# A change to a kernel

A Trainium2 kernel in raw Bass. Each change is traced through the code before it is run; then its result is given, and at the end why.

## The inputs

From the reference program:

~~~python
kernel_name = 'mk_adaln_attn_ffn_d2_seqx_r8_2a09cc'
~~~

The reference program's inputs, by name, type and shape:

~~~text
x: float32 [32, 32, 256]
itok_B_1_198: int32 [32]
itok_B_0_7: int32 [32]
cond_1: float32 [32, 1]
itok_Bx257_0_4111: int32 [32, 257]
itok_B_37_3939: int32 [32]
L0_cond_weights: float32 [200, 32, 32]
L0_attn_ln_g: float32 [256]
L0_attn_ln_b: float32 [256]
L0_attn_Wq: float32 [256, 256]
L0_attn_bq: float32 [256]
L0_attn_Wk: float32 [256, 256]
L0_attn_bk: float32 [256]
L0_attn_Wv: float32 [256, 256]
L0_attn_bv: float32 [256]
L0_attn_Wo: float32 [256, 256]
L0_attn_bo: float32 [256]
L0_cond2_Wg: float32 [256, 1024]
L0_cond2_Wu: float32 [256, 1024]
L0_cond2_Wd: float32 [1024, 256]
L0_cond2_Ag: float32 [8, 256, 16]
L0_cond2_Bg: float32 [8, 16, 1024]
L0_cond2_Au: float32 [8, 256, 16]
L0_cond2_Bu: float32 [8, 16, 1024]
L0_cond2_Ad: float32 [8, 1024, 16]
L0_cond2_Bd: float32 [8, 16, 256]
L0_ffn_w_gate: float32 [1024, 256]
L0_ffn_w_up: float32 [1024, 256]
L0_ffn_w_down: float32 [256, 1024]
L1_cond_Wq: float32 [256, 256]
L1_cond_Wk: float32 [256, 256]
L1_cond_Wv: float32 [256, 256]
L1_cond_Wo: float32 [256, 256]
L1_attn_Wq: float32 [256, 256]
L1_attn_Wk: float32 [256, 256]
L1_attn_Wv: float32 [256, 256]
L1_attn_Wo: float32 [256, 256]
L1_attn_bank_weights: float32 [16, 4]
L1_attn_memories: float32 [4, 16, 16, 16]
L1_attn_memory_norms: float32 [4, 16, 16]
L1_cond2_Wq: float32 [256, 256]
L1_cond2_Wk: float32 [128, 256]
L1_cond2_Wv: float32 [128, 256]
L1_cond2_Wo: float32 [256, 256]
L1_cond2_q_norm_scale: float32 [32]
L1_cond2_k_norm_scale: float32 [32]
L1_cond2_k_blocks: float32 [4112, 4, 16, 32]
L1_cond2_v_blocks: float32 [4112, 4, 16, 32]
L1_ffn_Wr: float32 [16, 256]
L1_ffn_bias: float32 [16]
L1_ffn_Wg: float32 [16, 256, 128]
L1_ffn_Wu: float32 [16, 256, 128]
L1_ffn_Wd: float32 [16, 128, 256]
L1_ffn_sWg: float32 [256, 128]
L1_ffn_sWu: float32 [256, 128]
L1_ffn_sWd: float32 [128, 256]
~~~

## The kernel

This version passes the check below. Parts that the changes do not touch are left out, as marked.

~~~python
import itertools
from contextlib import ExitStack
import numpy as np
import concourse.bass as bass
from concourse import mybir
F32 = mybir.dt.float32
F32R = mybir.dt.float32r
I32 = mybir.dt.int32
U32 = mybir.dt.uint32
ALU = mybir.AluOpType
ACT = mybir.ActivationFunctionType
AXX = mybir.AxisListType.X
P = 128
B, S, D = 32, 32, 256
# ... lines 15 to 22 left out
NE = 16
GRP, PHD = 4, 32
# ... lines 25 to 27 left out
KVROWS = 16 * NSLOT * BLK
NGT = B + B * S // P
# ... lines 30 to 32 left out
MOE_W = 3 * D
LOW = 3
# ... lines 35 to 41 left out
def constants():
# ... lines 43 to 49 left out
    c["quad"] = (p[:, None] // 32 == np.arange(4)[None, :]).astype(np.float32)
# ... lines 51 to 64 left out
    c["quad16"] = c["quad"] / np.float32(16)
# ... lines 66 to 82 left out
def layout(i):
# ... lines 84 to 106 left out
    at, cols = {}, []
# ... lines 108 to 110 left out
        at[k] = (n, n + v.shape[1])
# ... lines 112 to 145 left out
    wq = i["L1_cond2_Wq"].reshape(GRP, 2, PHD, D).transpose(1, 0, 2, 3).reshape(D, D)
    wo = i["L1_cond2_Wo"].reshape(D, GRP, 2, PHD).transpose(0, 2, 1, 3).reshape(D, D)
# ... lines 148 to 151 left out
    kv = [i["L1_cond2_" + n].transpose(0, 2, 1, 3).reshape(KVROWS, GRP * PHD) for n in ("k_blocks", "v_blocks")]
    f["cache"] = np.concatenate(kv, axis=1)
# ... lines 154 to 160 left out
def program(nc, small_at, x_tok_d, x_feat_d, mix_table, small_d, ints_d, wA_d, wB_d, wF_d, wG_d, wL_d, wP_d,
            cache, wR_d, wE_d, out):
# ... lines 163 to 166 left out
    with ExitStack() as ctx:
        sems = {}
        def sem(name):
            if name not in sems:
                sems[name] = ctx.enter_context(nc.semaphore(name))
            return sems[name]
# ... lines 173 to 179 left out
        wmid = sb("wmid", max(wA_d.shape[1] + wB_d.shape[1] + wL_d.shape[1], 6272))
        wmid_at = nc.sbuf_base - 4 * wmid.shape[1]
# ... lines 182 to 187 left out
        ps = ctx.enter_context(nc.psum_tensor("ps", [P, 8, 512], F32))
        def const(name):
            a, b = small_at[name]
            return small[:, a:b]
        def cut(t, at, n):
            return t[:, at:at + n]
        ident = const("ident")
# ... lines 195 to 208 left out
        at = [0]
# ... lines 210 to 243 left out
        blank = cut(wmid, 5504, ROW)
# ... lines 245 to 263 left out
        class Attention:
            def __init__(self, inp, w_at, in_ready, load, biased, out_to):
                self.inp, self.in_ready, self.load, self.biased, self.out_to = inp, in_ready, load, biased, out_to
                w = cut(wmid, w_at, 2048).rearrange("p (m c o) -> p m c o", m=4, c=KC)
# ... lines 268 to 383 left out
            def vector(self, dve):
                s = self.s
                def keep_values(i):
# ... lines 387 to 390 left out
                    bv = const("bv").rearrange("p (h a d) -> p h a d", h=8, a=2)
# ... lines 392 to 400 left out
                def up_to_exponent(g):
# ... lines 402 to 408 left out
                    nc.vector.scalar_tensor_tensor(o, ps[:, 0:4, (g % 2) * P:(g % 2 + 1) * P], scale,
                                                   const("causal").rearrange("p (b x) -> p b x", b=4),
# ... lines 411 to 424 left out
                def keep_projection(n):
                    for c in range(KC):
# ... lines 427 to 429 left out
                        if self.biased:
                            if c == 0 and n == 0:
                                dve.wait_ge(sem("ld_x_feat"), 16)
                            nc.vector.scalar_tensor_tensor(to, got, const("bo")[:, c:c + 1], to,
# ... lines 434 to 458 left out
            def scalar(self, act):
                s = self.s
                def keep_queries(q):
                    self.wait(act, "q_done", q + 1)
                    got = ps[:, Q_BANK_ATT, :].rearrange("p (c t) -> p c t", c=KC)
                    if self.biased:
                        for c in range(KC):
                            nc.scalar.activation(qT[:, c, q * D:(q + 1) * D], got[:, c, :], ACT.Identity,
                                                 bias=const("bq")[:, c:c + 1]).then_inc(s("q_kept"), 1)
                    else:
                        nc.scalar.activation(qT[:, :, q * D:(q + 1) * D], got, ACT.Identity).then_inc(s("q_kept"), 1)
                def keep_keys(q):
                    self.wait(act, "k_done", q + 1)
                    got = ps[:, K_BANK, :].rearrange("p (c t) -> p c t", c=KC)
                    for a in range(2):
                        par = const("parity")[:, a:a + 1]
                        if self.biased:
                            for c in range(KC):
                                nc.scalar.activation(kpar[:, c, a, q * D:(q + 1) * D], got[:, c, :], ACT.Identity,
                                                     bias=const("bk_parity")[:, 2 * c + a:2 * c + a + 1],
# ... lines 479 to 487 left out
                def place(g):
# ... lines 489 to 491 left out
                    for j in range(3):
                        q = slice(32 * j, 32 * j + 32)
# ... lines 494 to 531 left out
            def gpsimd(self, pool):
                s = self.s
                def shift(g):
                    sc = scor[:, g % 4, :].rearrange("p (h k) -> p h k", h=NH)
                    self.wait(pool, "max_done", g + 1)
                    nc.gpsimd.tensor_tensor(sc, sc, amax[:, g, :].unsqueeze(2).to_broadcast([P, NH, S]),
                                            ALU.subtract).then_inc(s("shifted"), 1)
                def normalize(g):
                    pr = prob[g % 3].rearrange("p (h k) -> p h k", h=NH)
                    self.wait(pool, "rec_done", g + 1)
                    nc.gpsimd.tensor_tensor(pr, pr, arec[:, g, :].unsqueeze(2).to_broadcast([P, NH, S]),
                                            ALU.mult).then_inc(s("normed"), 1)
                def place_last(g):
                    q = slice(96, 128)
# ... lines 546 to 563 left out
        class Gated:
# ... lines 565 to 600 left out
            def tensor(self, pe):
# ... lines 602 to 632 left out
                def down(i):
# ... lines 634 to 640 left out
                    cols = [(self.acc(n, oc), slice(oc * P, (oc + 1) * P), not self.lora) for oc in range(KC)]
                    if self.lora:
                        cols.append((ps[:, 2, :], slice(D, D + P), True))
# ... lines 644 to 668 left out
            def x_split_vector(self, dve, n):
                s = self.s
                h = slice(n * HALF, (n + 1) * HALF)
# ... lines 672 to 675 left out
            def x_split_scalar(self, act, n):
                h = slice(n * HALF, (n + 1) * HALF)
# ... lines 678 to 692 left out
            def keep_adapters(self, dve, n):
                s = self.s
                self.wait(dve, "down_done", self.nj * (n + 1))
                nc.vector.tensor_tensor(zdown[:, :].rearrange("p (b t) -> p b t", t=S),
                                        ps[:, 2, :].rearrange("p (b t) -> p b t", t=S),
                                        admask[:, 16 * n:16 * n + 16].unsqueeze(2).to_broadcast([P, 16, S]),
                                        ALU.mult).then_inc(s("zd_ready"), 1)
            def vector(self, dve):
                s = self.s
                for n in range(2):
                    if n >= self.early:
                        self.x_split_vector(dve, n)
                    if self.lora:
                        for m in range(2):
                            self.wait(dve, "z_done", 2 * n + m + 1)
                            nc.vector.tensor_tensor(
                                zmid[2 * n + m].rearrange("p (b t) -> p b t", t=S),
                                ps[:, (0, 6)[n] + m, :].rearrange("p (b t) -> p b t", t=S),
                                admask[:, 16 * n:16 * n + 16].unsqueeze(2).to_broadcast([P, 16, S]),
# ... lines 712 to 836 left out
        def row(name, n=None):
            c = const(name)[0:B, :]
            return c if n is None else c[:, 0:n]
        def prep_steps(dve):
# ... lines 841 to 857 left out
            yield 8, lambda: tt(eq, ublk.unsqueeze(1).to_broadcast([B, NU, NKEY]),
                             row("unum").unsqueeze(2).to_broadcast([B, NU, NKEY]), ALU.is_equal)
            yield 8, lambda: tt(eq, eq, tw.unsqueeze(2).to_broadcast([B, NU, NKEY]), ALU.mult)
# ... lines 861 to 871 left out
            for k, v in enumerate((wlo, whi, wval)):
                yield 1, lambda k=k, v=v: tt(spread[:, k], v.unsqueeze(1).to_broadcast([B, B, NWR]),
                                          row("seqeq").unsqueeze(2).to_broadcast([B, B, NWR]), ALU.mult)
            yield 1, lambda: tt(last32, krow[:, P:NKEY].unsqueeze(1).to_broadcast([B, 4, S]),
                             row("seqmod").unsqueeze(2).to_broadcast([B, 4, S]), ALU.mult)
# ... lines 877 to 882 left out
            for i in range(0, NGT, WT):
                shape = [P, WT, B * NWR]
                keys = key_row[:, i:i + WT].unsqueeze(2).to_broadcast(shape)
                lo, hi, val = [writer[:, k].unsqueeze(1).to_broadcast(shape) for k in range(3)]
# ... lines 887 to 896 left out
            yield 1, lambda: ts(tokpos, ints[:, NT:2 * NT], const("tok"), None, ALU.add)
            a3, k3 = [x.rearrange("p (g f) -> p g f", g=NT) for x in (ang, angk)]
            yield 1, lambda: tt(a3, tokpos.unsqueeze(2).to_broadcast([P, NT, 16]),
                             const("inv").unsqueeze(1).to_broadcast([P, NT, 16]), ALU.mult)
# ... lines 901 to 912 left out
            bw, own = const("bw_all"), const("bw_own")
# ... lines 914 to 947 left out
        pairs = cut(wmid, 4096 + 1024, NH // 2 * 32).rearrange("p (i e) -> p i e", i=NH // 2)
        lin_wq = cut(wmid, 4096, 512).rearrange("p (c o) -> p c o", c=KC)
        lin_wo = cut(wmid, 4096 + 512, 512).rearrange("p (c o) -> p c o", c=KC)
        nrc = cut(wmid, 4096 + 1024 + NH // 2 * 32, KC * NBANK * NH).rearrange("p (c m) -> p c m", c=KC)
# ... lines 952 to 976 left out
        def lin_tensor(pe):
# ... lines 978 to 985 left out
            def repeat(n, k):
# ... lines 987 to 992 left out
                q = slice(32 * r, 32 * r + 32)
                nc.tensor.matmul(ps[:, REP_BANK[k % 3], :], const("token")[q, :], sig[q, c, n * HALF:(n + 1) * HALF],
                                 start=True, stop=True).then_inc(sem("lin_repeated"), 1)
            def spread(n, x):
# ... lines 997 to 1003 left out
                for i in range(2):
                    for q in range(2):
                        rows, r = slice(64 * q + 32 * c, 64 * q + 32 * c + 32), 2 * (x % 2) + i
                        mm = nc.tensor.matmul(ps[:, 2 * (x % 2) + q, i * QT:(i + 1) * QT], const("sel")[rows, r * P:(r + 1) * P],
# ... lines 1008 to 1051 left out
        def lin_coef(dve):
# ... lines 1053 to 1055 left out
            nc.vector.tensor_reduce(cactive, const("norm_all"), AXX, ALU.add).then_inc(sem("lin_coef"), 1)
# ... lines 1057 to 1092 left out
                                        sig4[:, 4 * c + r, n * HALF:(n + 1) * HALF].rearrange("p (q t) -> p q t", q=2),
                                        ALU.mult).then_inc(sem("lin_scaled"), 1)
            def keep_projection(n):
                for c in range(KC):
                    dve.wait_ge(sem("lin_proj"), 2 * n + c + 1)
                    to = xT[:, c, n * HALF:(n + 1) * HALF]
                    nc.vector.tensor_tensor(to, ps[:, PROJ_BANK[n][c], :], to, ALU.add).then_inc(sem("lin_out"), 1)
            shares(0)
            for u in range(4):
                scaled(u)
                if u == 1:
                    lin_sigma(dve, 1, 0)
            scaled(4)
            scaled(5)
            lin_sigma(dve, 1, 1)
            scaled(6)
            scaled(7)
            shares(1)
            keep_projection(0)
            for u in range(8, 16):
                scaled(u)
            keep_projection(1)
        def lin_coef_scalar(act):
            nc.scalar.activation(rms[:, 8:12], rms[:, 8:12], ACT.Exp).then_inc(sem("lin_coef_exp"), 1)
            nc.scalar.activation(rms[:, 3:4], rms[:, 3:4], ACT.Exp).then_inc(sem("lin_coef_exp"), 1)
        def lin_first_scalar(act, c):
            act.wait_ge(sem("lin_neg"), c + 1)
            nc.scalar.activation(expo[:, c, :], neg[:, c, :], ACT.Exp).then_inc(sem("lin_exp"), 1)
        def lin_scalar(act):
            def keep_repeat(n, k):
                act.wait_ge(sem("lin_repeated"), 8 * n + k + 1)
                nc.scalar.activation(sig4[:, k, n * HALF:(n + 1) * HALF], ps[:, REP_BANK[k % 3], :], ACT.Copy)\
                    .then_inc(sem("lin_rep"), 1)
            def exponent(c):
                act.wait_ge(sem("lin_q"), 2 + c + 1)
                nc.scalar.activation(neg[:, c, :], ps[:, Q_BANK[1][c], :], ACT.Relu, scale=-1.0).then_inc(sem("lin_neg"), 1)
                act.wait_ge(sem("lin_neg"), 2 + c + 1)
                nc.scalar.activation(expo[:, c, :], neg[:, c, :], ACT.Exp, scale=-1.0).then_inc(sem("lin_exp"), 1)
            def keep_memories(n):
                for c in range(KC):
                    act.wait_ge(sem("lin_mem"), 2 * n + c + 1)
                    nc.scalar.activation(comb[:, c, n * HALF:(n + 1) * HALF], ps[:, MEM_BANK[n][c], :],
                                         ACT.Copy).then_inc(sem("lin_comb"), 1)
            for k in range(4):
                keep_repeat(0, k)
            exponent(0)
            for k in range(4, 8):
                keep_repeat(0, k)
            exponent(1)
            for k in range(3):
                keep_repeat(1, k)
            keep_memories(0)
            for k in range(3, 8):
                keep_repeat(1, k)
            keep_memories(1)
        qmask = cut(work, 0, 8192).rearrange("p (b g h t) -> p b g h t", b=B, g=GRP, h=2)
        newkv = cut(work, 8192, 2048).rearrange("p (g f) -> p g f", g=NT)
        kTs = [cut(work, a, 640).rearrange("p (b j) -> p b j", b=4) for a in (10240, 8192)]
        kv = cut(wbig, 0, NGT * 256).rearrange("p (i f) -> p i f", i=NGT)
        raw_k = cut(wmid, 5120, 1024).rearrange("p (g k f) -> p g k f", g=NT, k=GRP)
        sqr_k = cut(wmid, 1024, 1024).rearrange("p (g k f) -> p g k f", g=NT, k=GRP)
        qtok = cut(wmid, 3072, 2048).rearrange("p (g f) -> p g f", g=NT)
        raw_q = cut(work, 0, 2048).rearrange("p (g k f) -> p g k f", g=NT, k=8)
        sqr_q = cut(work, 2048, 2048).rearrange("p (g k f) -> p g k f", g=NT, k=8)
        turns_q = cut(work, 4096, 2048).rearrange("p (m g k f) -> p m g k f", m=4, g=4, k=8)
        turns_k = cut(work, 6144, 1024).rearrange("p (m g k f) -> p m g k f", m=4, g=4, k=GRP)
        tables = cut(wmid, 0, 1024).rearrange("p (u m g f) -> p u m g f", u=2, m=4, g=NT)
# ... lines 1160 to 1166 stand in the diff
        token_r = split_buf("token_rows", wbig_at, page_free + B // 4 * NKEY, P)
        assert page_free + B // 4 * NKEY + P <= wbig.shape[1]
        pst = small_buf(B * 6).rearrange("p (b x) -> p b x", b=B)
        oT = cut(wmid, 3072, 2048).rearrange("p (h t) -> p h t", h=2)
        cT = cut(work, 0, 2048).rearrange("p (c t) -> p c t", c=KC)
        page_w = cut(wpage, 0, 1024).rearrange("p (c o) -> p c o", c=KC)
        page_wo = cut(wpage, 1024, KC * (D + NE)).rearrange("p (c o) -> p c o", c=KC)
        wo_turned = cut(wmid, 2048, 512).rearrange("p (c k) -> p c k", c=KC)
        LOGIT_BANK = 6
        gsc = small_buf(KC * PHD).rearrange("p (a f) -> p a f", a=2)
        KIND = dict(q=(0, 8, raw_q, sqr_q, turns_q), k=(1, GRP, raw_k, sqr_k, turns_k))
        KV_AT, Q_AT = 0, 4
        def half_of(name, n):
            u, heads, raw, sqr, turns = KIND[name]
            g = slice(4 * n, 4 * n + 4)
            ms = rms[:, 0:64] if name == "q" else rms[:, 64:96]
            ms = ms.rearrange("p (g k) -> p g k", g=NT)[:, g, :]
            if name == "q":
                o = qtok[:, g, :].rearrange("p g (k f) -> p g k f", k=8)
            else:
                o = newkv[:, g, 0:P].rearrange("p g (k f) -> p g k f", k=GRP)
            return heads, raw[:, g], sqr[:, g], turns, ms, o, tables[:, u, :, g, :]
        def make_tables(dve):
            nc.vector.tensor_scalar(gsc[:, 0, :], const("qscale"), 1.0, None, ALU.add).then_inc(sem("page_table"), 1)
            nc.vector.tensor_scalar(gsc[:, 1, :], const("kscale"), 1.0, None, ALU.add).then_inc(sem("page_table"), 1)
            dve.wait_ge(sem("page_table"), 2)
            dve.wait_ge(sem("rope_ready"), 2)
            for u in (1, 0):
                for m, (w, at) in enumerate(((cosb, 0), (sinb, 16), (cosb, 16), (sinb, 0))):
                    nc.vector.tensor_tensor(tables[:, u, m], w, gsc[:, u:u + 1, at:at + 16].to_broadcast([P, NT, 16]),
                                            ALU.mult).then_inc(sem("page_table"), 1)
        def make_masks(dve):
            for q in range(B // 4):
                nc.vector.scalar_tensor_tensor(masks[:, q, :], const("jstep"), thr[:, q:q + 1], const("band"),
                                               ALU.subtract, ALU.min).then_inc(sem("page_table"), 1)
        def rotate(dve, name, n):
            heads, raw, sqr, turns, ms, o, tab = half_of(name, n)
            tt, i = nc.vector.tensor_tensor, n + (0 if name == "k" else 2)
            at = 7 * i
            dve.wait_ge(sem("page_raw"), i + 1)
            dve.wait_ge(sem("page_table"), 10 if name == "q" else 6)
            if n:
                dve.wait_ge(sem("page_rope"), at - 1)
            for m, f in enumerate((0, 16, 16, 0)):
                tt(turns[:, m], raw[:, :, :, f:f + 16], tab[:, m].unsqueeze(2).to_broadcast([P, 4, heads, 16]), ALU.mult)\
                    .then_inc(sem("page_rope"), 1)
            dve.wait_ge(sem("page_sqr"), i + 1)
            nc.vector.tensor_reduce(ms, sqr, AXX, ALU.add).then_inc(sem("page_ms"), 1)
            dve.wait_ge(sem("page_ms"), 2 * i + 1)
            nc.vector.tensor_scalar(ms, ms, 1.0 / PHD, 1e-6, ALU.mult, ALU.add).then_inc(sem("page_ms"), 1)
            dve.wait_ge(sem("page_rope"), at + 4)
            tt(o[:, :, :, 0:16], turns[:, 0], turns[:, 1], ALU.subtract).then_inc(sem("page_rope"), 1)
            tt(o[:, :, :, 16:32], turns[:, 2], turns[:, 3], ALU.add).then_inc(sem("page_rope"), 1)
            dve.wait_ge(sem("page_sqrt"), i + 1)
            nc.vector.reciprocal(ms, ms).then_inc(sem("page_rope"), 1)
            dve.wait_ge(sem("page_rope"), at + 7)
            tt(o, o, ms.unsqueeze(3).to_broadcast([P, 4, heads, PHD]), ALU.mult).then_inc(sem("page_rot"), 1)
        def page_tensor(pe):
            pe.wait_ge(sem("ld_wP"), 16)
            for at, cols in ((KV_AT, slice(2 * P, 4 * P)), (Q_AT, slice(0, 2 * P))):
                for g in range(NT):
                    if at == KV_AT and g % 4 == 0:
                        pe.wait_ge(sem("lin_out"), 2 + g // 2)
                    for k in range(KC):
                        mm = nc.tensor.matmul(ps[:, at + g // 2, (g % 2) * D:(g % 2 + 1) * D], xT[:, k, g * P:(g + 1) * P],
                                              page_w[:, k, cols], start=(k == 0), stop=(k == KC - 1))
                    if g % 4 == 3:
                        mm.then_inc(sem("page_proj"), 1)
            pe.wait_ge(sem("page_raw"), 4)
            for c in range(KC):
                for k in range(KC):
                    tr = nc.tensor.transpose(ps[:, 4, c * D + k * P:c * D + (k + 1) * P], page_wo[:, k, c * P:(c + 1) * P], ident)
            tr.then_inc(sem("fold_turned"), 1)
            pe.wait_ge(sem("fold_kept"), 1)
            for k in range(KC):
                for c in range(KC):
                    mm = nc.tensor.matmul(ps[:, 5, k * NE:(k + 1) * NE], wo_turned[:, c, k * P:(k + 1) * P],
                                          wrt[:, c * NE:(c + 1) * NE], start=(c == 0), stop=(c == KC - 1))
            mm.then_inc(sem("fold_done"), 1)
            for n in range(2):
                pe.wait_ge(sem("page_rot"), n + 3)
                pe.wait_ge(sem("page_v_raw"), 2)
                for hh in range(2):
                    for g in range(4 * n, 4 * n + 4):
                        tr = nc.tensor.transpose(ps[:, 2 * hh + n, (g % 4) * P:(g % 4 + 1) * P],
                                                 qtok[:, g, hh * P:(hh + 1) * P], ident)
                    tr.then_inc(sem("page_qt"), 1)
            pe.wait_ge(sem("page_qm"), 16)
            pe.wait_ge(sem("page_table"), 10 + B // 4)
            pe.wait_ge(sem("page_token"), 1)
            def keys(q4):
                pe.wait_ge(sem(f"overlay{q4 % 4}"), 16 * 5 * (q4 // 4 + 1))
                if q4:
                    pe.wait_ge(sem("page_kT"), 2 * q4)
                for j in range(4):
                    nc.tensor.transpose(ps[:, 0, j * P:(j + 1) * P], kv[:, 4 * q4 + j, 0:P], ident)
                nc.tensor.transpose(ps[:, 1, 0:P], kv[:, B + q4, 0:P], ident).then_inc(sem("page_k"), 1)
            def scores(b):
                pe.wait_ge(sem("page_kT"), 2 * (b // 4) + 2)
                if b >= 2:
                    pe.wait_ge(sem("page_exp"), 2 * b - 2)
                j = slice(32 * (b % 4), 32 * (b % 4) + 32)
                nc.tensor.matmul(ps[:, 2 + b % 2, 0:2 * NKEY].rearrange("p (a j) -> p a j", a=2), token_r[j, :],
                                 masks[j, b // 4, :].unsqueeze(1).to_broadcast([32, 2, NKEY]), start=True, stop=False)
                for a in range(2):
                    mm = nc.tensor.matmul(ps[:, 2 + b % 2, a * NKEY:(a + 1) * NKEY],
                                          qmask[:, b, 2 * a:2 * a + 2, :, :].rearrange("p g h t -> p (g h t)"),
                                          kTs[b // 4 % 2][:, b % 4, :], start=False, stop=(a == 1))
                mm.then_inc(sem("page_scores"), 1)
            def turn(b):
                pe.wait_ge(sem("page_norm"), 2 * (b + 1))
                if b >= 2:
                    pe.wait_ge(sem("page_pT"), b - 1)
                for a in range(2):
                    tr = nc.tensor.transpose(ps[:, 4 + b % 2, a * P:(a + 1) * P], pex[:, b % 3, a, 0:P], ident)
                tr.then_inc(sem("page_turned"), 1)
            def turn_last(q4):
                if q4:
                    pe.wait_ge(sem("page_lT"), q4)
                for a in range(2):
                    tr = nc.tensor.transpose(ps[:, 6, a * P:(a + 1) * P],
                                             plast[:, a, :, :].rearrange("p b j -> p (b j)"), ident)
                tr.then_inc(sem("page_lturned"), 1)
# ... lines 1290 to 1296 stand in the diff
                    for last in (True, False):
                        for g in range(GRP):
                            o = ps[32 * g:32 * g + 32, 7, 64 * j:64 * j + 64]
# ... lines 1300 to 1306 stand in the diff
                                                      start=False, stop=True)
                mm.then_inc(sem("page_pv"), 1)
            def logits(q4):
                pe.wait_ge(sem("page_o"), q4 + 1)
                for k in range(KC):
                    mm = nc.tensor.matmul(ps[:, LOGIT_BANK, D + q4 * NE:D + (q4 + 1) * NE], oT[:, k, q4 * P:(q4 + 1) * P],
                                          page_wo[:, k, D:D + NE], start=(k == 0), stop=(k == KC - 1))
                mm.then_inc(sem("route_logit"), 1)
            pe.wait_ge(sem("fold_kept"), 2)
            keys(0)
            scores(0)
            for b in range(B + 2):
                if b + 1 < B:
                    scores(b + 1)
                if 1 <= b <= B:
                    turn(b - 1)
                if b % 4 == 1 and b // 4 + 1 < B // 4:
                    keys(b // 4 + 1)
                if b >= 4 and b % 4 == 0:
                    turn_last(b // 4 - 1)
                if b >= 4 and b % 4 == 1:
                    values(b // 4 - 1)
                if b >= 4 and b % 4 == 3:
                    logits(b // 4 - 1)
            logits(B // 4 - 1)
        def page_vector(dve):
            tt = nc.vector.tensor_tensor
            for name in ("k", "q"):
                for n in range(2):
                    rotate(dve, name, n)
            for n in range(2):
                dve.wait_ge(sem("page_qt"), 2 * n + 1)
                for g in range(GRP):
                    nc.vector.tensor_scalar(qmask[:, 16 * n:16 * n + 16, g, 0, :],
                                            ps[:, n, :].rearrange("p (b t) -> p b t", t=S),
                                            const("quad16")[:, g:g + 1], None, ALU.mult).then_inc(sem("page_qm"), 1)
            def before(b):
                dve.wait_ge(sem("page_scores"), b + 1)
                nc.vector.tensor_reduce(pst[:, b, 0:2], ps[:, 2 + b % 2, 0:2 * NKEY].rearrange("p (a j) -> p a j", a=2),
                                        AXX, ALU.max, negate=True).then_inc(sem("page_max"), 1)
            def after(b):
                dve.wait_ge(sem("page_exp"), 2 * b + 2)
                nc.vector.reciprocal(pst[:, b, 4:6], pst[:, b, 2:4]).then_inc(sem("page_rec"), 1)
                dve.wait_ge(sem("page_rec"), b + 1)
                r = pst[:, b, 4:6].unsqueeze(2)
                if b % 4 == 0 and b:
                    dve.wait_ge(sem("page_lturned"), b // 4)
                x = pex[:, b % 3]
                tt(plast[:, :, b % 4, :], x[:, :, P:NKEY], r.to_broadcast([P, 2, S]), ALU.mult).then_inc(sem("page_norm"), 1)
                tt(x[:, :, 0:P], x[:, :, 0:P], r.to_broadcast([P, 2, P]), ALU.mult).then_inc(sem("page_norm"), 1)
            def keep(b):
                dve.wait_ge(sem("page_turned"), b + 1)
                if b % 4 == 0 and b:
                    dve.wait_ge(sem("page_pv"), b // 4)
                nc.vector.tensor_copy(pT[:, b % 4], ps[:, 4 + b % 2, 0:2 * P].rearrange("p (a q) -> p a q", a=2))\
                    .then_inc(sem("page_pT"), 1)
            for b in range(B + 2):
                if b < B:
                    before(b)
                if 1 <= b <= B:
                    after(b - 1)
                if b >= 2:
                    keep(b - 2)
        def page_scalar(act):
            def copies(name, n, bank, off):
                heads, raw, sqr, _, _, _, _ = half_of(name, n)
                got = ps[:, bank + 2 * n:bank + 2 * n + 2, :].rearrange("p b (g x) -> p (b g) x", g=2)
                i = n + (0 if name == "k" else 2)
# ... lines 1375 to 1397 left out
            act.wait_ge(sem("fold_done"), 1)
# ... lines 1399 to 1402 left out
            for n in range(2):
                act.wait_ge(sem("page_qt"), 2 * n + 2)
                for g in range(GRP):
                    nc.scalar.activation(qmask[:, 16 * n:16 * n + 16, g, 1, :],
                                         ps[:, 2 + n, :].rearrange("p (b t) -> p b t", t=S), ACT.Copy,
                                         scale=const("quad16")[:, g:g + 1]).then_inc(sem("page_qm"), 1)
            def keep_last(q4):
                act.wait_ge(sem("page_lturned"), q4 + 1)
                if q4 >= 2:
                    act.wait_ge(sem("page_pv"), q4 - 1)
                nc.scalar.activation(plastT[:, q4 % 2], ps[:, 6, 0:2 * P].rearrange("p (a q) -> p a q", a=2),
                                     ACT.Copy).then_inc(sem("page_lT"), 1)
            def keep_output(q4):
                act.wait_ge(sem("page_pv"), q4 + 1)
# ... lines 1417 to 1458 left out
        def after(n, t=work, top=[r0 + 704]):
            top[0] += n
            return cut(t, top[0] - n, n)
        both, place, own = [after(P).rearrange("p (g e) -> p g e", g=NT) for _ in range(3)]
        before = after(P)
        placef = after(2 * NT).rearrange("p (c g) -> p c g", c=2)
        ebase, dbase, n128, tiles, ahead, delta = [after(NE) for _ in range(6)]
# ... lines 1466 to 1469 left out
        homes = [(wmid, 2048 + MOE_W * k) for k in range(5)] + [(wbig, 8000 + MOE_W * k) for k in range(2)]
        homes += [(wbig, 12544 + MOE_W * k) for k in range(4)] + [(work, a + MOE_W * k) for a in (4096, 8704) for k in range(2)]
        w_over = [cut(t, a, MOE_W) for t, a in homes]
        w_low = cut(wbig, NGT * 256, LOW * MOE_W).rearrange("p (e f) -> p e f", e=LOW)
        w_high = cut(work, 11264, (NE + 1 - LOW) * MOE_W).rearrange("p (e f) -> p e f", e=NE + 1 - LOW)
# ... lines 1475 to 1479 left out
        runs = [after((4 + NT) * NE).rearrange("p (g e) -> p g e", e=NE) for _ in range(2)]
# ... lines 1481 to 1489 left out
        def route_tensor(pe):
# ... lines 1491 to 1502 left out
            def other_groups():
                pe.wait_ge(sem("route_step"), ROUTE_UPTO)
                upto_g = runs[1]
                nc.tensor.matmul(ps[:, 2, P:2 * P], const("ones"), upto_g[:, 3:3 + NT, :].rearrange("p g e -> p (g e)"),
                                 start=False, stop=True)
                nc.tensor.matmul(ps[:, 2, 2 * P:2 * P + NE], const("ones"), upto_g[:, 3 + NT, :], start=True, stop=True)\
# ... lines 1509 to 1525 left out
        def route_vector(dve):
            tt, ts = nc.vector.tensor_tensor, nc.vector.tensor_scalar
            bc = lambda a: a.unsqueeze(2).to_broadcast([P, NT, NE])
# ... lines 1529 to 1535 left out
            e16 = const("e16")
            for buf in runs:
                step_done(nc.vector.memset(buf[:, 0:4, :].rearrange("p g e -> p (g e)"), 0.0))
            step_done(ts(before, const("jnum")[:, 0:P], const("slot_at"), None, ALU.is_gt))
            step_done(ts(ebase, e16, float(P), None, ALU.mult))
            step_done(ts(dbase, e16, -float(P), float(P * (NE - 1)), ALU.mult, ALU.add))
            step_done(tt(pairs_lt, e16.unsqueeze(1).to_broadcast([P, NE, NE]), e16.unsqueeze(2).to_broadcast([P, NE, NE]), ALU.is_lt))
# ... lines 1543 to 1545 left out
            link(tt(logit, ps[:, LOGIT_BANK, D:D + P].rearrange("p (g e) -> p g e", g=NT),
                    const("rbias").unsqueeze(1).to_broadcast([P, NT, NE]), ALU.add))
# ... lines 1548 to 1552 left out
            step_done(tt(rst[:, :, 0:2], best[:, :, 0:2], best[:, :, 0:1].to_broadcast([P, NT, 2]), ALU.subtract))
# ... lines 1554 to 1558 left out
            e3 = e16.unsqueeze(1).to_broadcast([P, NT, NE])
# ... lines 1560 to 1577 left out
            over_experts = lambda a: a.unsqueeze(1).to_broadcast([P, NT, NE])
# ... lines 1579 to 1581 left out
            link(tt(steps7, n128.unsqueeze(2).to_broadcast([P, NE, 7]), e16[:, 1:8].unsqueeze(1).to_broadcast([P, NE, 7]),
                    ALU.is_gt))
            link(nc.vector.tensor_reduce(tiles, steps7, AXX, ALU.add))
            link(tt(pairs_lt, pairs_lt, tiles.unsqueeze(1).to_broadcast([P, NE, NE]), ALU.mult))
# ... lines 1586 to 1598 left out
        def over_vector(dve):
# ... lines 1600 to 1605 left out
            by_tile = lambda a: a.unsqueeze(1).to_broadcast([P, NOVER, NE])
            number = const("e16")[:, 0:NOVER].unsqueeze(2).to_broadcast([P, NOVER, NE])
# ... lines 1608 to 1611 left out
            link(tt(over_t, over_oh, by_tile(const("e16")), ALU.mult))
            link(nc.vector.tensor_reduce(jw, over_t, AXX, ALU.add))
            link(ts(jw, jw, float(P), const("slot_at"), ALU.mult, ALU.add))
# ... lines 1615 to 1617 left out
        def tile_w(t):
            return w_low[:, t, :] if t < LOW else w_high[:, t - LOW, :] if t < NE else w_over[t - NE]
        def experts_tensor(pe):
# ... lines 1621 to 1646 left out
            pe.wait_ge(sem("ld_wE_low"), 16)
# ... lines 1648 to 1661 left out
        def experts_vector(dve):
# ... lines 1663 to 1678 left out
            for q in range(5):
                if q < 4:
                    g = slice(2 * q, 2 * q + 2)
# ... lines 1682 to 1741 left out
        shared = w_high[:, NE - LOW, :]
        wguE, wdE = [shared[:, a:a + n * w].rearrange("p (k n) -> p k n", k=n) for a, n, w in ((0, 2 * KC, P), (2 * D, 1, D))]
        lora = {"first": [ag, au], "down_second": bd[:, 0, :]}
        state = {}
        def prep_vector(first):
            def run(dve, i):
                if "prep" not in state:
                    state["prep"] = prep_run(dve)
                state["prep"](PREP[first + i])
            return run
        def prep_tensor(pe, i):
            if i != SPREAD_UNIT:
                return
            pe.wait_ge(sem("prep_step"), N_SPREAD)
            nc.tensor.transpose(ps[:, 3, 0:B], krow[:, 0:P], ident[0:B, 0:B])
            nc.tensor.matmul(ps[:, 3, B:NGT], last32.rearrange("p q j -> p (q j)"), row("seqdiv"), start=True, stop=True)
            nc.tensor.matmul(ps[:, 3, 64:64 + 3 * B * NWR], row("ones"), spread.rearrange("p k b s -> p (k b s)"),
                             start=True, stop=True).then_inc(sem("prep_spread"), 1)
        def angles_scalar(act, i):
            if i != 15:
                return
            act.wait_ge(sem("prep_step"), N_PREP)
            nc.scalar.activation(sinb.rearrange("p g f -> p (g f)"), ang[:, :], ACT.Sin).then_inc(sem("rope_ready"), 1)
            nc.scalar.activation(cosb.rearrange("p g f -> p (g f)"), angc[:, :], ACT.Sin).then_inc(sem("rope_ready"), 1)
            lin_coef_scalar(act)
        def gather(dst, table, rows, bound=None):
            return nc.gpsimd.indirect_dma_start(
                dst, None, table, bass.IndirectOffsetOnAxis(ap=rows.bitcast(U32), axis=0),
                **({} if bound is None else {"bounds_check": bound, "oob_is_err": False}))
        def cached_rows(pool, i):
            if i == 0:
                pool.wait_ge(sem("ffn_z_done"), 4)
                pool.wait_ge(sem("prep_step"), N_SPREAD + 3)
            for t in range(i * B // UNITS, (i + 1) * B // UNITS):
                gather(kv[:, t, :], cache, key_rowi[:, t:t + 1]).then_inc(sem("cached"), 16)
        ffn_a = Gated([], xT, wguA, wdA, HID // P, ("att_out", 0), "ld_wF", ("att_pv_done", NT), ("att_pv_done", NT),
                      lora=lora, out_to=yT, extra_tensor=prep_tensor, extra_vector=prep_vector(0))
        ffn_b = Gated([ffn_a], yT, wguB, wdB, HID // P, ("ffn_out", 0), "ld_wG", ("ffn_up_done", 15), ("ffn_down_done", 15),
                      add=True, out_to=xT, extra_vector=prep_vector(UNITS), extra_scalar=angles_scalar, extra_gpsimd=cached_rows)
        ffn_a.following, ffn_b.early = ffn_b, 1
        moe = Gated([ffn_a, ffn_b], cT, wguE, wdE, 1, ("page_out", 0), "ld_wE", ("page_pv", B // 4), ("page_pv", B // 4),
                    add=True, out_to=xT, splits=(xs_e, gus_e, dns_e))
        block = ctx.enter_context(nc.Block())
        @block.sync
        def _(sp):
            sp.dma_start(ints[:, :], ints_d).then_inc(sem("ld_ints"), 16)
            sp.dma_start(x_tok.rearrange("p g f -> p (g f)"), x_tok_d).then_inc(sem("ld_x_tok"), 16)
            sp.dma_start(small[:, 0:n_early], small_d[:, 0:n_early]).then_inc(sem("ld_early"), 16)
            for pair in range(NT // 2):
                sp.wait_ge(sem(f"mix_gather{pair}"), 32)
                if pair == 1:
                    sp.dma_start(wmid[:, 0:2048], wA_d).then_inc(sem("ld_wA"), 16)
            sp.dma_start(small[:, n_early:], small_d[:, n_early:]).then_inc(sem("ld_small"), 16)
            sp.dma_start(xT.rearrange("p c t -> p (c t)"), x_feat_d).then_inc(sem("ld_x_feat"), 16)
            n = wF_d.shape[1]
            pieces = 3
            cuts = [n * i // pieces for i in range(pieces + 1)]
            for i in range(pieces):
                sp.wait_ge(sem("att_scores_done"), i + 1)
                sp.dma_start(wbig[:, cuts[i]:cuts[i + 1]], wF_d[:, cuts[i]:cuts[i + 1]]).then_inc(sem("ld_wF"), 16)
            sp.wait_ge(sem("att_scores_done"), 4)
            sp.dma_start(wbig[:, n:n + wG_d.shape[1]], wG_d).then_inc(sem("ld_wG"), 16)
            sp.dma_start(wmid[:, 2048:4096], wB_d).then_inc(sem("ld_late"), 16)
            sp.dma_start(wmid[:, 4096:4096 + wL_d.shape[1]], wL_d).then_inc(sem("ld_late"), 16)
            sp.dma_start(wrt[:, :], wR_d).then_inc(sem("ld_late"), 16)
            sp.wait_ge(sem("att_out"), ATT_TOTAL["out"])
            sp.dma_start(sorted_d.rearrange("(t p) f -> p t f", p=P),
                         blank.unsqueeze(1).to_broadcast([P, N_TILE, ROW])).then_inc(sem("sorted_blank"), 16)
            sp.wait_ge(sem("ffn_out"), 8)
# ... lines 1811 to 1824 stand in the diff
                sp.dma_start(x_tile[:, t, :], sorted_d.rearrange("(t p) f -> p t f", p=P)[:, t, :]).then_inc(sem(f"x_read{n}"), 16)
            sp.wait_ge(sem("route_place"), 3)
            sp.wait_ge(sem("ffn_out"), moe.count("out", 4))
            for j in range(NOVER):
                if j >= 3:
                    sp.wait_ge(sem(f"w_over{j % 3}"), 16 * (j // 3))
                row = nc.sync.value_load(over_w[0:1, j:j + 1], min_val=0, max_val=NE * P)
                sp.dma_start(w_over[j], wE_d[bass.ds(row, P), :]).then_inc(sem(f"w_over{j % 3}"), 16)
            sp.wait_ge(sem("y_sent0"), 16 * 16)
            sp.wait_ge(sem("y_sent1"), 16 * 15)
            for q in range(4):
                for c in range(2):
                    sp.dma_start(chosen[:, 2 * q:2 * q + 2, c, :],
                                 chosen_d.rearrange("(c g p) f -> c p g f", c=2, p=P)[c, :, 2 * q:2 * q + 2])\
                        .then_inc(sem(f"chosen{q}"), 16)
            for q in range(4):
                sp.wait_ge(sem("ffn_out"), moe.count("out", 4 + q + 1))
                sp.dma_start(out.rearrange("(c p) t -> p c t", p=P)[:, :, q * D:(q + 1) * D],
                             xT[:, :, q * D:(q + 1) * D]).then_inc(sem("stored"), 16)
            sp.wait_ge(sem("stored"), 64)
        @block.gpsimd
        def _(pool):
            pool.wait_ge(sem("mix_rows"), 1)
            for g in range(NT):
                gather(mix_w[:, g, :], mix_table, mix_rows[:, g:g + 1]).then_inc(sem(f"mix_gather{g // 2}"), 16)
            att_a.gpsimd(pool)
            ffn_a.gpsimd(pool)
            ffn_b.gpsimd(pool)
            pool.wait_ge(sem("ffn_down_done"), ffn_b.count("down_done", 16))
            nc.gpsimd.memset(vpar.rearrange("p g a h d -> p (g a h d)"), 0.0).then_inc(sem("zeroed"), 1)
            nc.gpsimd.memset(pdiag.rearrange("p r h q -> p (r h q)"), 0.0).then_inc(sem("zeroed"), 1)
            nc.gpsimd.tensor_copy(token_r, const("token")).then_inc(sem("page_token"), 1)
            pool.wait_ge(sem("cached"), 16 * B)
            att_b.gpsimd(pool)
# ... lines 1859 to 1883 stand in the diff
        def _(act):
            act.wait_ge(sem("masks"), 1)
            z = zeros.unsqueeze(1).to_broadcast([P, 8, 512])
            nc.scalar.activation(vpar.rearrange("p g a h d -> p g (a h d)"), z, ACT.Copy).then_inc(sem("zeroed"), 1)
            nc.scalar.activation(pdiag.rearrange("p r h q -> p (r h q)").rearrange("p (k x) -> p k x", k=8), z, ACT.Copy)\
                .then_inc(sem("zeroed"), 1)
            for h in range(2):
                act.wait_ge(sem("mix_var"), h + 1)
                nc.scalar.activation(rstd[:, 4 * h:4 * h + 4], rstd[:, 4 * h:4 * h + 4], ACT.Sqrt)\
                    .then_inc(sem("mix_sqrt"), 1)
            att_a.scalar(act)
            ffn_a.scalar(act)
            ffn_b.scalar(act)
            act.wait_ge(sem("ffn_down_done"), ffn_b.count("down_done", 16))
            att_b.scalar(act)
            lin_scalar(act)
            page_scalar(act)
            route_scalar(act)
            moe.scalar(act)
            experts_scalar(act)
        @block.vector
        def _(dve):
            nc.vector.memset(zeros, 0.0).then_inc(sem("masks"), 1)
            dve.wait_ge(sem("ld_ints"), 16)
            nc.vector.scalar_tensor_tensor(mix_rows, ints[:, 0:NT], 32.0, ints[:, ints_d.shape[1] - NT:ints_d.shape[1]],
                                           ALU.mult, ALU.add).then_inc(sem("mix_rows"), 1)
            dve.wait_ge(sem("ld_early"), 16)
            nc.vector.tensor_scalar(admask[:, :], ints[:, 2 * NT:2 * NT + B], const("adapter"), None, ALU.is_equal)\
                .then_inc(sem("masks"), 1)
            nc.vector.memset(blank[:, 0:D + 1], 0.0).then_inc(sem("masks"), 1)
            nc.vector.tensor_copy(blank[:, D + 1:ROW].bitcast(I32), no_token).then_inc(sem("masks"), 1)
            nc.vector.tensor_scalar(temps[:, :], const("temp"), 4.0, 0.25, ALU.min, ALU.mult).then_inc(sem("masks"), 1)
            def mix_moments(pair):
                dve.wait_ge(sem("mixed"), 2 * pair + 2)
                for g in (2 * pair, 2 * pair + 1):
                    nc.vector.bn_stats(stats[:, g, :], ps[:, pair, (g % 2) * D:(g % 2 + 1) * D]).then_inc(sem("mix_moments"), 1)
                for g in (2 * pair, 2 * pair + 1):
                    dve.wait_ge(sem("mix_moments"), 4 * pair + g % 2 + 1)
                    nc.vector.bn_aggr(meanvar[:, g, :], stats[:, g, :]).then_inc(sem("mix_moments"), 1)
            def mix_normalize(h):
                q = slice(4 * h, 4 * h + 4)
                dve.wait_ge(sem("mix_moments"), 8 * h + 8)
                nc.vector.tensor_scalar(rstd[:, q], meanvar[:, q, 1], 1e-5, None, ALU.add).then_inc(sem("mix_var"), 1)
                dve.wait_ge(sem("mix_sqrt"), h + 1)
                nc.vector.reciprocal(rstd[:, q], rstd[:, q]).then_inc(sem("mix_rstd"), 1)
                dve.wait_ge(sem("mix_rstd"), h + 1)
                for g in range(4 * h, 4 * h + 4):
                    nc.vector.tensor_scalar(xn_tok[:, g, :], ps[:, g // 2, (g % 2) * D:(g % 2 + 1) * D],
                                            meanvar[:, g, 0:1], rstd[:, g:g + 1], ALU.subtract, ALU.mult)\
                        .then_inc(sem("mix_norm"), 1)
            def mix_affine(h):
                for c in range(KC):
                    dve.wait_ge(sem("mix_turned"), 2 * h + c + 1)
                    nc.vector.tensor_scalar(xnT[:, c, h * HALF:(h + 1) * HALF], ps[:, 4 + 2 * c + h, :],
                                            const("ln_g")[:, c:c + 1], const("ln_b")[:, c:c + 1], ALU.mult, ALU.add)\
                        .then_inc(sem("mix_out"), 1)
            mix_moments(0)
            mix_moments(1)
            mix_normalize(0)
            mix_moments(2)
            mix_affine(0)
            mix_moments(3)
            mix_normalize(1)
            mix_affine(1)
            att_a.vector(dve)
            dve.wait_ge(sem("masks"), 5)
            ffn_a.vector(dve)
# ... lines 1951 to 1960 left out
        def _(pe):
            pe.wait_ge(sem("ld_x_tok"), 16)
            def mix(g):
                pe.wait_ge(sem(f"mix_gather{g // 2}"), 32)
                for j in range(4):
                    q = slice(32 * j, 32 * j + 32)
# ... lines 1967 to 2006 left out
~~~

## The check

Each version is built for the chip and then run in the instruction-level simulator with its race detector on. The run must end, and the outputs must be finite and agree with the reference within bounds. A version can fail by a data race, a semaphore race, a deadlock, NaN or inf, wrong values, a read of memory that it has not written, or a refusal by the build. The simulator fills memory that was never written with NaN and refuses most reads of bytes that still belong to an earlier tile.

## Change 1, to the kernel above

~~~diff
--- before.py
+++ after.py
@@ -1160,7 +1160,6 @@
         pT = cut(wmid, 0, 1024).rearrange("p (b a q) -> p b a q", b=4, a=2)
         plast = cut(wmid, 1024, 256).rearrange("p (a b j) -> p a b j", a=2, b=4)
         plastT = cut(wmid, 1280, 512).rearrange("p (r a q) -> p r a q", r=2, a=2)
-        vlast = cut(wmid, 1792, 1024).rearrange("p (r b f) -> p r b f", r=2, b=4)
         pex = cut(wmid, 5120, 960).rearrange("p (r a j) -> p r a j", r=3, a=2)
         page_free = MOE_COLS + wP_d.shape[1]
         masks = split_buf("masks", wbig_at, page_free, B // 4 * NKEY).rearrange("p (q j) -> p q j", q=B // 4)
@@ -1290,7 +1289,6 @@
             def values(q4):
                 pe.wait_ge(sem("page_lT"), q4 + 1)
                 pe.wait_ge(sem("page_pT"), 4 * q4 + 4)
-                pe.wait_ge(sem("page_vlast"), q4 + 1)
                 if q4:
                     pe.wait_ge(sem("page_o"), q4)
                 for j in range(4):
@@ -1300,7 +1298,8 @@
                             q = slice((g % 2) * 64, (g % 2) * 64 + 64)
                             v = slice(32 * g, 32 * g + 32)
                             if last:
-                                nc.tensor.matmul(o, vlast[:, q4 % 2, j, v], plastT[:, q4 % 2, g // 2, q],
+                                new = slice(32 * j, 32 * j + 32)
+                                nc.tensor.matmul(o, kv[new, B + q4, P:2 * P][:, v], plastT[new, q4 % 2, g // 2, q],
                                                  start=True, stop=False)
                             else:
                                 mm = nc.tensor.matmul(o, kv[:, 4 * q4 + j, P:2 * P][:, v], pT[:, j, g // 2, q],
@@ -1811,14 +1810,15 @@
             sp.dma_start(wpage, wP_d).then_inc(sem("ld_wP"), 16)
             sp.wait_ge(sem("lin_scaled"), 16)
             sp.wait_ge(sem("lin_mem"), 4)
-            by_expert = wE_d.rearrange("(e p) f -> p e f", p=P)
-            sp.dma_start(w_high, by_expert[:, LOW:NE + 1, :]).then_inc(sem("ld_wE"), 16)
-            sp.dma_start(w_low, by_expert[:, 0:LOW, :]).then_inc(sem("ld_wE_low"), 16)
             for n in range(2):
                 sp.wait_ge(sem("page_rot"), n + 1)
                 sp.wait_ge(sem("page_v_raw"), n + 1)
                 sp.dma_start(new_kv[n * HALF:(n + 1) * HALF, :].rearrange("(g p) f -> p g f", p=P),
                              newkv[:, 4 * n:4 * n + 4, :]).then_inc(sem("page_new"), 16)
+            sp.wait_ge(sem("overlay0"), 16 * 5)
+            by_expert = wE_d.rearrange("(e p) f -> p e f", p=P)
+            sp.dma_start(w_high, by_expert[:, LOW:NE + 1, :]).then_inc(sem("ld_wE"), 16)
+            sp.dma_start(w_low, by_expert[:, 0:LOW, :]).then_inc(sem("ld_wE_low"), 16)
             sp.wait_ge(sem("sent"), 16 * 2 * NT)
             sp.wait_ge(sem("ffn_up_done"), moe.count("up_done", 2))
             for n, t in enumerate((slice(0, 4), slice(4, NE), slice(NE, N_TILE))):
@@ -1859,25 +1859,12 @@
             pool.wait_ge(sem("prep_step"), N_PREP)
             order = [t for q4 in range(B // 4) for t in [B + q4] + list(range(4 * q4, 4 * q4 + 4))]
             pool.wait_ge(sem("page_new"), 32)
-            def last_values(q4):
-                pool.wait_ge(sem(f"overlay{q4 % 4}"), 16 * 5 * (q4 // 4 + 1))
-                if q4 == 0:
-                    pool.wait_ge(sem("fold_done"), 1)
-                if q4 >= 2:
-                    pool.wait_ge(sem("page_pv"), q4 - 1)
-                nc.gpsimd.tensor_tensor(vlast[:, q4 % 2], kv[:, B + q4, P:2 * P].unsqueeze(1).to_broadcast([P, 4, P]),
-                                        const("quad").unsqueeze(2).to_broadcast([P, 4, P]), ALU.mult)\
-                    .then_inc(sem("page_vlast"), 1)
             pool.wait_ge(sem("page_rot"), 2)
             for n, t in enumerate(order):
                 q4 = n // 5
                 if q4 >= 4 and n % 5 == 0:
                     pool.wait_ge(sem(f"overlay{q4 % 4}"), 16 * 5)
                 gather(kv[:, t, :], new_kv, new_rowi[:, t:t + 1], T - 1).then_inc(sem(f"overlay{q4 % 4}"), 16)
-                if n % 5 == 4 and n >= 10:
-                    last_values(n // 5 - 2)
-            last_values(B // 4 - 2)
-            last_values(B // 4 - 1)
             moe.gpsimd(pool)
             experts_gpsimd(pool)
         @block.scalar
~~~

### Trace

1. The diff, in order.
 - Hunk 1 drops `vlast` (wmid 1792..2816).
 - Hunk 2 drops PE's `page_vlast` wait in `values`.
 - Hunk 3 makes the `last` matmul contract 32 partitions: `kv[new, B + q4, P:2 * P][:, v]` against `plastT[new, q4 % 2, g // 2, q]`, into bank 7.
 - Hunk 4 moves the `w_high` and `w_low` loads behind both `new_kv` stores and a new SP wait, `overlay0` >= 80.
 - Hunk 5 drops `last_values` from Pool: its multiply, its `page_vlast` increments, and its waits on `overlay*`, `fold_done` and `page_pv`.

2. Does any use of `vlast` or `page_vlast` remain? The single reader (the matmul), the single writer (`last_values`) and the single printed wait all leave together. `wo_turned` at wmid 2048..2560 shared bytes with `vlast`, which explains the old `fold_done` wait. With no Pool write there, that wait guards nothing. wmid 1280..1792 is `plastT` and does not move.

3. Is the arithmetic the same? The old stationary was `kv[p, B+q4, P+f] * quad[p, j]`, and `quad` is 1 only where p // 32 == j. For j = 0 that keeps partitions 0..31, for j = 2 it keeps 64..95, and for j = 3 it keeps 96..127. The old product over 128 partitions therefore equals a product over `new`. `plastT` is the transpose of `plast[:, a, :, :]` flattened as "(b j)", so its partitions 32j..32j+31 hold batch j of the group. `r` index q4 % 2, `a` index g // 2 and column window q are unchanged. Values agree, apart from omitted additions of zero.

4. Operand legality. `kv[new, B + q4, P:2 * P]` is [32, 128], and `[:, v]` makes it [32, 32]. The moving operand is [32, 64] and the output `ps[32g:32g+32, 7, 64j:64j+64]` is [32, 64]. Both inputs start at partition 32j, with j up to 3 giving 96. The tile is (32j, 32g). The Trainium skill, TensorE page, allows rows and columns at 0/32/64/96 and measures 4x4 packing with K=M=32. As for the dtype pairing, the `False` branch already pairs `kv` from wbig with `pT` from wmid, and `plastT` is another cut of wmid.

5. Who writes the new operand before PE reads it? `order` puts tile B+q4 first in each group of five gathers, all incrementing `overlay{q4 % 4}`. `keys(q4)` waits for `16 * 5 * (q4 // 4 + 1)`.
 - q4 = 0: `keys(0)` waits for overlay0 >= 80 before the loop, and `values(0)` runs at b = 5.
 - q4 = 4: `keys(4)` runs at b = 13 with overlay0 >= 160, and `values(4)` at b = 21.
 - q4 = 7: `keys(7)` runs at b = 25 with overlay3 >= 160, and `values(7)` at b = 33, the last trip of range(34).
 Each PE wait covers all five DMAs of its group, because Pool issues the second five on a semaphore only after it reached 80. The key transpose in `keys` already reads all 128 partitions of the same gathered rows. No row is newly exposed to unwritten bytes by the narrower read.

6. Is `plastT` ready and kept? `values` still waits `page_lT` >= q4+1. ACT's `keep_last` waits `page_pv` >= q4-1 before reusing a slot: for q4 = 2 it needs `page_pv` 1, posted by the final matmul of `values(0)`. PE completes in program order, so the earlier row-tile reads are finished then too.

7. Accumulation bits in bank 7. The order for each j is four `last` matmuls with start=True (g = 0..3), then four K=128 ones with start=False. For j = 0, g = 0 the start clears bank 7 in quadrant 0 and sets columns 0..63; g = 1 touches quadrant 1 only. The K=128 matmul for g = 0 finds set bits on its own columns and adds. At j = 1 the start clears quadrant 0 again, but columns 0..63 are complete and the data survives. For j = 3 the columns are 192..255. The zero-region rule is met as before.

8. Do different row tiles now collide in bank 7? The skill's PSUM page warns of two TensorE writes from different row tiles into one bank x quadrant. For quadrant 0 the writes are: row tile 0 (j = 0), all rows (K=128), row tile 32 (j = 1), all rows, row tile 64, all rows, row tile 96, all rows. Between two disjoint row tiles there is always a matmul to that same quadrant covering every row group. It shares rows with both neighbours, so neither neighbour can run beside it in separate sub-arrays, and MATMULs start and complete in program order. The four consecutive `last` matmuls share one row tile and differ in column tile, which the page permits. `scores` likewise follows a K=32 start with K=128 accumulation into one bank. This is the riskiest spot, and the `False` row between trips closes it.

9. Can the moved SP wait lock up? overlay0 reaches 80 from Pool's first five gathers. They need `page_new` 32 and `page_rot` 2. `page_new` comes from the two stores SP issues before the new wait; those need `page_rot` and `page_v_raw` 2, produced in the page stage from `ld_wP`, which SP loads earlier. Nothing printed on that path needs `ld_wE`: `moe` and the experts stand behind the page stage on PE, ACT, DVE and Pool. The chain has no cycle.

10. Is the later weight load ordered against memory? `w_high` fills work 11264..22016 and `w_low` wbig 10240..12544. `newkv` (8192..10240) and the `kTs` slots (up to 10880) end below the first; `kv` ends at 10240, below the second. The `lin_scaled` and `lin_mem` waits still precede the loads. The weights once sat in these bytes from an earlier time, so a page-stage writer there would already have destroyed them. Readers wait on `ld_wE` and `ld_wE_low`, still incremented by the same DMAs.

11. Is the new overlay0 wait ambiguous? Pool issues the q4 = 4 gathers only after overlay0 >= 80, so the first 80 can come only from group 0. Later increments leave a >= 80 wait satisfied.

12. What did Pool's lost waits protect further on? Pool may enter `moe.gpsimd` earlier. The body of that method is left out. `moe` is built with ("page_pv", B // 4) and ("page_out", 0) as its readiness points, and experts work depends on routing. Printed lines show no write that relied on `last_values`. Gather bursts become at most about four groups of five before the overlay0 wait, fewer than the 32 cached gathers issued without a wait on `cached`.

13. Weighing: the block slice matches the mask, the gathers are covered by `keys`, and the load move only adds order. The riskiest new access is the row-tiled write into bank 7, closed by the interleaved K=128 matmuls. Residual doubt rests on how the checker treats mixed row tiles and on the omitted Pool bodies. The forecast is a pass.

Verdict before the run: it passes the check (chance of passing: 85 in 100).

### Result

The version failed with a data race.

~~~text
PsumBankConflict: PSUM bank conflict (core 0): PE WRITE(ps) and the earlier PE WRITE(ps) both use PSUM bank 7, partitions 0-31, and nothing orders them: the earlier instruction is PE instruction #1856 and engine PE is only synchronized with PE instructions through #1845. PSUM collision: two Tensor Engine matmuls from different row tiles (stationary operands at SBUF partitions 0 and 32, tiling mode 32x32) write the same PSUM bank quadrant (partitions 0-31 and 0-31) without ordering. The PE array runs different row tiles of one tiling mode concurrently; on trn2 this is NRT error 1004 (PSUM_COLLISION) at 4 or more fp32 columns per matmul and silently wrong sums at 1-2 columns.
Prior Instruction I-5940 :  PE Matmult wait:S[page_pT]>=4 out=[dt.float32@ps_set+3584:[[4096, 32], [1, 64]]] in=[dt.float32@wmid_set+1280:[[6272, 32], [1, 64]], dt.float32@wbig_set+8320:[[16128, 32], [1, 32]]] start_tensor_calc=True stop_tensor_calc=False tile_size=(32, 32) tile_position=(0, 0) 
Current Instruction I-5948 :  PE Matmult out=[dt.float32@ps_set+3648:[[4096, 32], [1, 64]]] in=[dt.float32@wmid_set+201984:[[6272, 32], [1, 64]], dt.float32@wbig_set+524416:[[16128, 32], [1, 32]]] start_tensor_calc=True stop_tensor_calc=False tile_size=(32, 32) tile_position=(32, 0) 
~~~

## Trying a fix

Both writes are `last` matmuls of `values(0)`. Offset 3584 is bank 7 column 0, so j = 0, g = 0; offset 3648 is column 64, so j = 1, g = 0. The `wmid` offset 201984 is 32 * 6272 + 1280, hence row tile 32. Change 1 set this off by cutting the contraction to `new`: before it every matmul here covered all 128 rows. The four K=128 matmuls between the trips come after the prior write but give PE no completion wait, so step 8 mistook their position for ordering. A repair can supply such a wait at each j boundary, where the row tile changes. Between groups the `page_o` wait likely orders tile 96 before tile 0, and `scores` reuses a bank only after `page_exp`.

~~~diff
--- before.py
+++ after.py
@@ -1293,4 +1293,7 @@
                     pe.wait_ge(sem("page_o"), q4)
                 for j in range(4):
+                    if j:
+                        mm.then_inc(sem("page_row"), 1)
+                        pe.wait_ge(sem("page_row"), 3 * q4 + j)
                     for last in (True, False):
                         for g in range(GRP):
~~~

At j = 1, 2 and 3 the preceding trip's final K=128 matmul increments `page_row`, and PE waits for it before changing row tile. Three increments per group make `3 * q4 + j` exact; j = 3 ends with `page_pv` alone, so no matmul gets two increments. The awaited matmul is already issued, so no cycle arises, and the new semaphore replaces `page_vlast`. The remaining risk is a second fault from the moved loads or Pool's lost waits, which the first report could hide. Chance of passing: 84 in 100.

The patched version passed the check.

The run confirms that a completion wait at each j boundary clears the report and that no further fault shows in the simulator; the patched version was not run on a chip. The patch cures the fault and keeps the change. It waits a little later than the reported pair needs: an increment on the g = 3 `last` matmul is another place. The `page_o` reading rests on left-out lines, as its "likely" says, and the increments of `page_exp` stand in left-out lines too.

## Why change 1 failed

The rule that decides the case stands in the message and on the PSUM page of the Trainium skill: TensorE writes from different row tiles of one tiling mode into one bank and quadrant need ordering from software. Before the change, every matmul in `values` contracted all 128 partitions, so no two of them sat in different row tiles and queue order was enough. The skill gives error 1004 or silently wrong sums as the measured harm of such row tiles. Whether the K=128 matmuls between would keep these apart on a chip is unclear and not run.

The trace in hindsight. Step 8 went wrong. It raised the right question and closed it with "neither neighbour can run beside it in separate sub-arrays". That was an inference: the skill's PSUM page leaves the separation of different row tiles to software. Program order of starts and completions was taken as enough, although the measured collision is itself between matmuls of one queue. Step 13 rests on the same reading where it calls the write "closed by the interleaved K=128 matmuls".

The step's comparison with `scores` was also unsound. There the next use of the same bank by another row tile stands behind `pe.wait_ge(sem("page_exp"), 2 * b - 2)`, a semaphore round trip through another engine. Inside the j loop of the failing `values` no wait is printed; listing the waits between j = 0 and j = 1 would have shown none.

Step 4 cited the 4x4 packing measurement as support, but only for legality. The skill's row for it sends output "to nrow PSUM banks", whereas here all four row tiles share bank 7. The patched version keeps that bank and puts a wait at each change of row tile.

To carry over. When a change narrows a matmul's contraction to 32 or 64 partitions, so that matmuls sit in different row tiles, list the PSUM bank and quadrant of each row tile's output. Where two row tiles of one tiling mode share both, look for a semaphore wait on the earlier write's completion or an explicit drain between them; a full-height matmul between them does not count as ordering for this checker.
